# Placement of the residual-row sends to `xr` around the routing table and the first expert step

A Trainium2 kernel in Tile, reviewed for correctness before it was run.

## The reference

~~~python
import numpy as np
import jax
import jax.numpy as jnp
def _softmax(x, axis=-1):
    return jax.nn.softmax(x, axis=axis)
def _gelu(x):
    return jax.nn.gelu(x, approximate=True)
def _silu(x):
    return jax.nn.silu(x)
def _sigmoid(x):
    return jax.nn.sigmoid(x)
def _layernorm(x, axis=-1, eps=1e-05):
    m = jnp.mean(x, axis=axis, keepdims=True)
    v = jnp.var(x, axis=axis, keepdims=True)
    return (x - m) / jnp.sqrt(v + eps)
def _scatter_add(tgt, idx, src, axis=0):
    return tgt.at[idx].add(src)
def _segment_sum(src, seg, n):
    return jax.ops.segment_sum(src, seg, n)
kernel_name = 'mk_gnn_ffn_d1_gnn_r16_0338d9'
def setup_inputs(seed: int=0):
    np.random.seed(seed)
    _w = jnp.asarray
    def _rec_inputs():
        import jax
        import jax.numpy as jnp
        _gk = jax.random.key(seed)
        x = -0.000364 + 1 * jax.random.normal(jax.random.fold_in(_gk, 1), (625, 768), jnp.float32)
        src = jax.random.randint(jax.random.fold_in(_gk, 2), (20000,), 0, 625, jnp.int32)
        dst = jax.random.randint(jax.random.fold_in(_gk, 3), (20000,), 0, 625, jnp.int32)
        _o = jnp.argsort(dst, stable=True)
        src = src[_o]
        dst = dst[_o]
        return (x, src, dst)
    x, src, dst = _rec_inputs()
    def _L0_gnn_setup():
        import jax, jax.numpy as jnp
        import numpy as np
        N_NODES = 1250
        N_EDGES = 10000
        IN_DIM = 768
        HID = 256
        HEADS = 4
        OUT_DIM = 768
        LN_EPS = 1e-05
        def _add_self_loops(edge_index, n):
            loop = jnp.arange(n, dtype=edge_index.dtype)
            return jnp.concatenate([edge_index, jnp.stack([loop, loop])], axis=1)
        def gat_conv(x, edge_index, W, a_src, a_dst, bias, heads, out_ch, concat):
            n = x.shape[0]
            ei = _add_self_loops(edge_index, n)
            src, dst = (ei[0], ei[1])
            xl = (x @ W).reshape(n, heads, out_ch)
            alpha_src = jnp.einsum('nhc,hc->nh', xl, a_src)
            alpha_dst = jnp.einsum('nhc,hc->nh', xl, a_dst)
            e = jax.nn.leaky_relu(alpha_src[src] + alpha_dst[dst], 0.2)
            m = jax.ops.segment_max(e, dst, num_segments=n)
            e = jnp.exp(e - m[dst])
            s = jax.ops.segment_sum(e, dst, num_segments=n)
            alpha = e / (s[dst] + 1e-16)
            msg = xl[src] * alpha[:, :, None]
            out = jax.ops.segment_sum(msg, dst, num_segments=n)
            out = out.reshape(n, heads * out_ch) if concat else out.mean(axis=1)
            return out + bias
        def layer_norm(x, g, b):
            mu = jnp.mean(x, axis=-1, keepdims=True)
            var = jnp.var(x, axis=-1, keepdims=True)
            return (x - mu) * jax.lax.rsqrt(var + LN_EPS) * g + b
        key = jax.random.key(seed)
        ks = jax.random.split(key, 16)
        s = 0.02
        HC = HID * HEADS
        return {'x': jax.random.normal(ks[0], (N_NODES, IN_DIM), jnp.float32), 'edge_index': jax.random.randint(ks[1], (2, N_EDGES), 0, N_NODES, jnp.int64 if jax.config.jax_enable_x64 else jnp.int32), 'W1': jax.random.normal(ks[2], (IN_DIM, HC), jnp.float32) * s, 'a_src1': jax.random.normal(ks[3], (HEADS, HID), jnp.float32) * s, 'a_dst1': jax.random.normal(ks[4], (HEADS, HID), jnp.float32) * s, 'b1': jnp.zeros((HC,), jnp.float32), 'g1': jnp.ones((HC,), jnp.float32), 'be1': jnp.zeros((HC,), jnp.float32), 'Wr1': jax.random.normal(ks[5], (IN_DIM, HC), jnp.float32) * s, 'br1': jnp.zeros((HC,), jnp.float32), 'W2': jax.random.normal(ks[6], (HC, OUT_DIM), jnp.float32) * s, 'a_src2': jax.random.normal(ks[7], (1, OUT_DIM), jnp.float32) * s, 'a_dst2': jax.random.normal(ks[8], (1, OUT_DIM), jnp.float32) * s, 'b2': jnp.zeros((OUT_DIM,), jnp.float32), 'g2': jnp.ones((OUT_DIM,), jnp.float32), 'be2': jnp.zeros((OUT_DIM,), jnp.float32), 'Wr2': jax.random.normal(ks[9], (HC, OUT_DIM), jnp.float32) * s, 'br2': jnp.zeros((OUT_DIM,), jnp.float32)}
    _L0_gnn_all = _L0_gnn_setup()
    _L0_gnn_in = {k: v for k, v in _L0_gnn_all.items() if k in ('W1', 'a_src1', 'a_dst1', 'b1', 'g1', 'be1', 'Wr1', 'br1', 'W2', 'a_src2', 'a_dst2', 'b2', 'g2', 'be2', 'Wr2', 'br2')}
    del _L0_gnn_all
    def _L0_ffn_setup():
        import jax, jax.numpy as jnp
        import numpy as np
        B, T, D = (2, 1024, 768)
        H, HS = (12, 64)
        E, K = (8, 1)
        DF = 4 * D
        EPS = 1e-05
        def _ln(x, g, b):
            mu = jnp.mean(x, axis=-1, keepdims=True)
            var = jnp.mean(jnp.square(x - mu), axis=-1, keepdims=True)
            return (x - mu) * jax.lax.rsqrt(var + EPS) * g + b
        key = jax.random.key(seed)
        ks = jax.random.split(key, 12)
        s = 0.02
        return {'x': jax.random.normal(ks[0], (B, T, D), dtype=jnp.float32), 'ln1_g': jnp.ones((D,), jnp.float32), 'ln1_b': jnp.zeros((D,), jnp.float32), 'ln2_g': jnp.ones((D,), jnp.float32), 'ln2_b': jnp.zeros((D,), jnp.float32), 'Wq': jax.random.normal(ks[1], (H, D, HS), jnp.float32) * s, 'Wk': jax.random.normal(ks[2], (H, D, HS), jnp.float32) * s, 'Wv': jax.random.normal(ks[3], (H, D, HS), jnp.float32) * s, 'Wp': jax.random.normal(ks[4], (D, D), jnp.float32) * s, 'bp': jnp.zeros((D,), jnp.float32), 'Wg': jax.random.normal(ks[5], (D, E), jnp.float32) * s, 'W1': jax.random.normal(ks[6], (E, D, DF), jnp.float32) * s, 'b1': jnp.zeros((E, DF), jnp.float32), 'W2': jax.random.normal(ks[7], (E, DF, D), jnp.float32) * s, 'b2': jnp.zeros((E, D), jnp.float32)}
    _L0_ffn_all = _L0_ffn_setup()
    _L0_ffn_in = {k: v for k, v in _L0_ffn_all.items() if k in ('ln1_g', 'ln1_b', 'ln2_g', 'ln2_b', 'Wq', 'Wk', 'Wv', 'Wp', 'bp', 'Wg', 'W1', 'b1', 'W2', 'b2')}
    del _L0_ffn_all
    return {'x': x, 'src': src, 'dst': dst, 'L0_gnn_W1': _L0_gnn_in['W1'], 'L0_gnn_a_src1': _L0_gnn_in['a_src1'], 'L0_gnn_a_dst1': _L0_gnn_in['a_dst1'], 'L0_gnn_b1': _L0_gnn_in['b1'], 'L0_gnn_g1': _L0_gnn_in['g1'], 'L0_gnn_be1': _L0_gnn_in['be1'], 'L0_gnn_Wr1': _L0_gnn_in['Wr1'], 'L0_gnn_br1': _L0_gnn_in['br1'], 'L0_gnn_W2': _L0_gnn_in['W2'], 'L0_gnn_a_src2': _L0_gnn_in['a_src2'], 'L0_gnn_a_dst2': _L0_gnn_in['a_dst2'], 'L0_gnn_b2': _L0_gnn_in['b2'], 'L0_gnn_g2': _L0_gnn_in['g2'], 'L0_gnn_be2': _L0_gnn_in['be2'], 'L0_gnn_Wr2': _L0_gnn_in['Wr2'], 'L0_gnn_br2': _L0_gnn_in['br2'], 'L0_ffn_ln1_g': _L0_ffn_in['ln1_g'], 'L0_ffn_ln1_b': _L0_ffn_in['ln1_b'], 'L0_ffn_ln2_g': _L0_ffn_in['ln2_g'], 'L0_ffn_ln2_b': _L0_ffn_in['ln2_b'], 'L0_ffn_Wq': _L0_ffn_in['Wq'], 'L0_ffn_Wk': _L0_ffn_in['Wk'], 'L0_ffn_Wv': _L0_ffn_in['Wv'], 'L0_ffn_Wp': _L0_ffn_in['Wp'], 'L0_ffn_bp': _L0_ffn_in['bp'], 'L0_ffn_Wg': _L0_ffn_in['Wg'], 'L0_ffn_W1': _L0_ffn_in['W1'], 'L0_ffn_b1': _L0_ffn_in['b1'], 'L0_ffn_W2': _L0_ffn_in['W2'], 'L0_ffn_b2': _L0_ffn_in['b2']}
def reference(x, src, dst, L0_gnn_W1, L0_gnn_a_src1, L0_gnn_a_dst1, L0_gnn_b1, L0_gnn_g1, L0_gnn_be1, L0_gnn_Wr1, L0_gnn_br1, L0_gnn_W2, L0_gnn_a_src2, L0_gnn_a_dst2, L0_gnn_b2, L0_gnn_g2, L0_gnn_be2, L0_gnn_Wr2, L0_gnn_br2, L0_ffn_ln1_g, L0_ffn_ln1_b, L0_ffn_ln2_g, L0_ffn_ln2_b, L0_ffn_Wq, L0_ffn_Wk, L0_ffn_Wv, L0_ffn_Wp, L0_ffn_bp, L0_ffn_Wg, L0_ffn_W1, L0_ffn_b1, L0_ffn_W2, L0_ffn_b2):
    import jax
    import jax.numpy as jnp
    def _L0_gnn_ref(x, edge_index, W1, a_src1, a_dst1, b1, g1, be1, Wr1, br1, W2, a_src2, a_dst2, b2, g2, be2, Wr2, br2):
        import jax, jax.numpy as jnp
        import numpy as np
        N_NODES = 1250
        N_EDGES = 10000
        IN_DIM = 768
        HID = 256
        HEADS = 4
        OUT_DIM = 768
        LN_EPS = 1e-05
        def _add_self_loops(edge_index, n):
            loop = jnp.arange(n, dtype=edge_index.dtype)
            return jnp.concatenate([edge_index, jnp.stack([loop, loop])], axis=1)
        def gat_conv(x, edge_index, W, a_src, a_dst, bias, heads, out_ch, concat):
            n = x.shape[0]
            ei = _add_self_loops(edge_index, n)
            src, dst = (ei[0], ei[1])
            xl = (x @ W).reshape(n, heads, out_ch)
            alpha_src = jnp.einsum('nhc,hc->nh', xl, a_src)
            alpha_dst = jnp.einsum('nhc,hc->nh', xl, a_dst)
            e = jax.nn.leaky_relu(alpha_src[src] + alpha_dst[dst], 0.2)
            m = jax.ops.segment_max(e, dst, num_segments=n)
            e = jnp.exp(e - m[dst])
            s = jax.ops.segment_sum(e, dst, num_segments=n)
            alpha = e / (s[dst] + 1e-16)
            msg = xl[src] * alpha[:, :, None]
            out = jax.ops.segment_sum(msg, dst, num_segments=n)
            out = out.reshape(n, heads * out_ch) if concat else out.mean(axis=1)
            return out + bias
        def layer_norm(x, g, b):
            mu = jnp.mean(x, axis=-1, keepdims=True)
            var = jnp.var(x, axis=-1, keepdims=True)
            return (x - mu) * jax.lax.rsqrt(var + LN_EPS) * g + b
        h0 = x
        h = gat_conv(x, edge_index, W1, a_src1, a_dst1, b1, HEADS, HID, True)
        h = layer_norm(h, g1, be1)
        h = jax.nn.relu(h)
        h = h + (h0 @ Wr1 + br1)
        h1 = h
        h = gat_conv(h, edge_index, W2, a_src2, a_dst2, b2, 1, OUT_DIM, False)
        h = layer_norm(h, g2, be2)
        h = h + (h1 @ Wr2 + br2)
        return h
    def _L0_ffn_ref(x, ln1_g, ln1_b, ln2_g, ln2_b, Wq, Wk, Wv, Wp, bp, Wg, W1, b1, W2, b2):
        import jax, jax.numpy as jnp
        import numpy as np
        B, T, D = (2, 1024, 768)
        H, HS = (12, 64)
        E, K = (8, 1)
        DF = 4 * D
        EPS = 1e-05
        def _ln(x, g, b):
            mu = jnp.mean(x, axis=-1, keepdims=True)
            var = jnp.mean(jnp.square(x - mu), axis=-1, keepdims=True)
            return (x - mu) * jax.lax.rsqrt(var + EPS) * g + b
        b, t, d = x.shape
        h = _ln(x, ln1_g, ln1_b)
        q = jnp.einsum('btd,hds->bhts', h, Wq)
        k = jnp.einsum('btd,hds->bhts', h, Wk)
        v = jnp.einsum('btd,hds->bhts', h, Wv)
        scores = jnp.einsum('bhts,bhus->bhtu', q, k) * d ** (-0.5)
        causal = jnp.tril(jnp.ones((t, t), dtype=bool))
        scores = jnp.where(causal, scores, -jnp.inf)
        att = jax.nn.softmax(scores, axis=-1)
        out = jnp.einsum('bhtu,bhus->bhts', att, v)
        out = out.transpose(0, 2, 1, 3).reshape(b, t, d)
        x = x + out @ Wp + bp
        h2 = _ln(x, ln2_g, ln2_b).reshape(-1, d)
        gate_logits = h2 @ Wg
        w, sel = jax.lax.top_k(gate_logits, K)
        w = jax.nn.softmax(w.astype(jnp.float32), axis=-1).astype(x.dtype)
        n = h2.shape[0]
        combine = jnp.zeros((n, Wg.shape[1]), x.dtype).at[jnp.arange(n)[:, None], sel].add(w)
        hid = jax.nn.relu(jnp.einsum('nd,edf->enf', h2, W1) + b1[:, None, :])
        y = jnp.einsum('enf,efd->end', hid, W2) + b2[:, None, :]
        moe = jnp.einsum('ne,end->nd', combine, y)
        return x + moe.reshape(b, t, d)
    edge_index = jnp.stack([src, dst])
    x = x + _L0_gnn_ref(_layernorm(x, axis=-1), edge_index, L0_gnn_W1, L0_gnn_a_src1, L0_gnn_a_dst1, L0_gnn_b1, L0_gnn_g1, L0_gnn_be1, L0_gnn_Wr1, L0_gnn_br1, L0_gnn_W2, L0_gnn_a_src2, L0_gnn_a_dst2, L0_gnn_b2, L0_gnn_g2, L0_gnn_be2, L0_gnn_Wr2, L0_gnn_br2)
    x = x + _L0_ffn_ref(_layernorm(x, axis=-1)[None], L0_ffn_ln1_g, L0_ffn_ln1_b, L0_ffn_ln2_g, L0_ffn_ln2_b, L0_ffn_Wq, L0_ffn_Wk, L0_ffn_Wv, L0_ffn_Wp, L0_ffn_bp, L0_ffn_Wg, L0_ffn_W1, L0_ffn_b1, L0_ffn_W2, L0_ffn_b2)[0]
    return x
_drawn_inputs = setup_inputs
def setup_inputs(seed=0):
    import zlib
    import numpy as np
    out = dict(_drawn_inputs(seed))
    spreads = {'L0_gnn_b1': (0.0, 0.1),
     'L0_gnn_g1': (1.0, 0.2),
     'L0_gnn_be1': (0.0, 0.1),
     'L0_gnn_br1': (0.0, 0.1),
     'L0_gnn_b2': (0.0, 0.1),
     'L0_gnn_g2': (1.0, 0.2),
     'L0_gnn_be2': (0.0, 0.1),
     'L0_gnn_br2': (0.0, 0.1),
     'L0_ffn_ln1_g': (1.0, 0.2),
     'L0_ffn_ln1_b': (0.0, 0.1),
     'L0_ffn_ln2_g': (1.0, 0.2),
     'L0_ffn_ln2_b': (0.0, 0.1),
     'L0_ffn_bp': (0.0, 0.1),
     'L0_ffn_b1': (0.0, 0.269),
     'L0_ffn_b2': (0.0, 0.1)}
    factors = {'L0_ffn_Wq': 8.0, 'L0_ffn_Wk': 8.0, 'L0_gnn_a_dst2': 3.244}
    for name, (base, spread) in spreads.items():
        noise = np.random.default_rng([zlib.crc32(name.encode()), seed]).standard_normal(out[name].shape)
        drawn = base * np.exp(spread * noise) if base else spread * noise
        out[name] = jnp.asarray(drawn.astype(out[name].dtype))
    for name, factor in factors.items():
        out[name] = (out[name] * factor).astype(out[name].dtype)
    return out
~~~

## The kernel before

This version passed the check below.

Parts that the change does not touch are left out, as marked.

~~~python
from contextlib import ExitStack, nullcontext
import concourse.bass as bass
import concourse.tile as tile
from concourse import mybir
from concourse.bass import ds
from concourse.masks import make_identity
from concourse._compat import with_exitstack
F32 = mybir.dt.float32
F16 = mybir.dt.float16
BF16 = mybir.dt.bfloat16
I32 = mybir.dt.int32
U32 = mybir.dt.uint32
AF = mybir.ActivationFunctionType
OP = mybir.AluOpType
AX = mybir.AxisListType
PSUM = bass.MemoryType.PSUM
DRAM = bass.MemoryType.DRAM
N = 625
R = 125
T = N // R
XR = 120
D = 768
KD = D // 128
HC = 1024
KH = HC // 128
HEADS, HID = 4, 256
NE = 20000
EJ = NE // R
GJ = 4
G = EJ // GJ
GE = R * GJ
MAXIN = 126
SH = -(-N // 3)
FIELD = 256.0
SH2 = (N + 1) // 2
FIELD2 = 4096.0
PART = 16
ROUND = 12582912.0
H, HS = 12, 64
E, DF = 8, 3072
B = 128
NS = E + N // B
AHEAD = 24
WARM = 20
FILL = 28
SHUFFLE = (0, 3, 2, 4, 1, 5, 6, 7)
Q = 32
U = B // Q + 1
TA = 3
RE = 640
NR = E * RE + 2 * B
FC = 1024
NFC = DF // FC
NK = DF // 128
BH = E * NK // 2
BLK = FC // 128
NEG = -1.0e30
EPS = 1e-5
ORDER = mybir.DependencyInfo(mybir.DependencyClass.Sync, mybir.DependencyReason.DATA)
# ... lines 60 to 62 left out
def gnn_moe_kernel(ctx: ExitStack, tc: tile.TileContext, p, out):
    nc = tc.nc
    const = ctx.enter_context(tc.tile_pool(name="const", bufs=1))
    keep = ctx.enter_context(tc.tile_pool(name="keep", bufs=1))
    small = ctx.enter_context(tc.tile_pool(name="small", bufs=4))
    dram = ctx.enter_context(tc.tile_pool(name="dram", bufs=1, space=DRAM))
    early = ctx.enter_context(ExitStack())
    wp = early.enter_context(tc.tile_pool(name="wp", bufs=4))
    xg = dram.tile([NR, D], F32, name="xg")
    xr = dram.tile([NR, D + 1], F32, name="xr")
    xid_all = keep.tile([128, T, D + 1], F32, name="xid")
    xid = xid_all[:R]
    x = xid[:, :, :D]
    bT_all = keep.tile([128, E * NK], F32, name="bT_all")
    nc.gpsimd.iota(xid.bitcast(I32)[:, :, D:D + 1].rearrange("p t o -> p (t o)"),
                   pattern=[[R, T]], base=0, channel_multiplier=1)
    def wload(name, k, n, src):
        w = wp.tile([128, 3072], F32, tag="w", name=name)
# ... lines 81 to 90 left out
    ident = const.tile([128, 128], F32, name="ident")
    make_identity(nc, ident)
    eps = const.tile([128, 1], F32, name="eps")
    nc.vector.memset(eps, EPS)
    eps2 = const.tile([128, 1], F32, name="eps2")
    nc.vector.memset(eps2, EPS * EPS)
    nc.scalar.activation(small.tile([R, 1], F32, name="sd"), eps[:R], AF.Sqrt)
    before32 = const.tile([R, R], F32, name="before32")
# ... lines 99 to 101 left out
    before = const.tile([R, R], BF16, name="before")
    nc.vector.tensor_copy(before, before32)
    ones = const.tile([R, R], BF16, name="ones")
    nc.vector.memset(ones, 1.0)
    idr = ident[:R, :R]
    def norm_stats(a, n):
        st = small.tile([R, 2, 6], F32, name="st")
        for i in range(2):
            nc.vector.bn_stats(st[:, i, :], a[:, i * (n // 2):(i + 1) * (n // 2)])
        mv = small.tile([R, 2], F32, name="mv")
        nc.vector.bn_aggr(mv, st.rearrange("p a b -> p (a b)"))
        sd = small.tile([R, 1], F32, name="sd")
        nc.scalar.activation(sd, mv[:, 1:2], AF.Sqrt, bias=eps[:R])
        rs = small.tile([R, 1], F32, name="rstd")
# ... lines 116 to 126 left out
    with tc.tile_pool(name="gnn", bufs=1) as gp:
        C = gp.tile([R, T, N], F32, name="C")
        yT = gp.tile([128, T * D], F32, tag="yT", name="yT")[:, :KD * N]
        yT = yT.rearrange("p (k n) -> p k n", k=KD)
        xl = gp.tile([R, T, HC], F32, tag="xl", name="xl1")
        rows = gp.tile([R, HEADS, N], F32, tag="rows", name="rows1")
        al = gp.tile([R, 2, T, HEADS], F32, tag="al", name="al1")
        def load_bc(tag, v, n, eng=nc.gpsimd):
            b = gp.tile([B, D if tag == "bc4" else HC], F32, tag=tag, name=tag)
            eng.dma_start(b[:, :n], row_bcast(v, n))
            return b[:R, :n]
        def residual(t):
            pr = gp.tile([R, HC], F32, name="pr", bufs=3)
# ... lines 140 to 145 left out
        def raised(rows, al, t, h):
            z = gp.tile([R, N], F32, name="z", bufs=4)
# ... lines 148 to 154 left out
        with tc.tile_pool(name="oneh", bufs=12) as op_, \
                tc.tile_pool(name="cps", bufs=1, space=PSUM) as cps_, \
                tc.tile_pool(name="pps", bufs=3, space=PSUM) as pps:
            bb = []
            flat = op_.tile([2 * G, GE + MAXIN], F32, name="flat", bufs=1)
# ... lines 160 to 179 left out
            for i in range(2):
                bb.append(op_.tile([BH, 128], F32, name=f"bb{i}", bufs=1))
                nc.sync.dma_start(bb[i], p["L0_ffn_b1"].rearrange("e (k p) -> (e k) p", p=128)
                                  [i * BH:(i + 1) * BH, :])
            def etile(shape, name, dtype=F32):
                return op_.tile([R] + shape, dtype, name=name, bufs=1)
# ... lines 186 to 196 left out
            cps = cps_.tile([R, T, 512], F32, name="cps")
            counting = ExitStack()
            ah = counting.enter_context(tc.tile_pool(name="ahead", bufs=AHEAD))
# ... lines 200 to 206 left out
            def step(n, at, on_act):
                o = ah.tile([R, n], F16, name=f"step{n}", bufs=2 if n > R + SH else None)
# ... lines 209 to 213 left out
            def target(n, at, weight):
                o = ah.tile([R, n], F16, name=f"oh{n}", bufs=2 if n > R else None)
# ... lines 216 to 240 left out
            pt = pps.tile([128, 512], F32, tag="p1", name="pt")
# ... lines 242 to 245 left out
            pt0 = pps.tile([128, 512], F32, tag="p1", name="pt0")
# ... lines 247 to 257 left out
            def deviation(t):
                st = small.tile([R, 2, 6], F32, name="st")
                for i in range(2):
                    nc.vector.bn_stats(st[:, i, :], x[:, t, i * (D // 2):(i + 1) * (D // 2)])
                mv = small.tile([R, 2], F32, name="mv")
                nc.vector.bn_aggr(mv, st.rearrange("p a b -> p (a b)"))
                sd = small.tile([R, 1], F32, name="sd")
                nc.scalar.activation(sd, mv[:, 1:2], AF.Sqrt, bias=eps[:R])
                return mv, sd
            def normalized(t, mv, sd):
                rs = small.tile([R, 1], F32, name="rstd")
                nc.vector.reciprocal(rs, sd)
                y = op_.tile([R, D], F32, name="y", bufs=2)
# ... lines 271 to 277 left out
            tli = op_.tile([1, G], I32, name="tli", bufs=1)
# ... lines 279 to 296 left out
            def overlaps():
# ... lines 298 to 302 left out
                cnti = op_.tile([1, T - 1], I32, name="cnti", bufs=1)
# ... lines 304 to 314 left out
            oki = op_.tile([1, 1], I32, name="oki", bufs=1)
            def examine():
                nc.vector.tensor_copy(flat[:G, GE:], ahead)
                bad = op_.tile([G, 2], F32, name="bad", bufs=1)
                for i, (d, op) in enumerate(((1, OP.is_gt), (MAXIN, OP.is_equal))):
                    m = op_.tile([G, GE], F32, name="wrong", bufs=1)
# ... lines 321 to 323 left out
                one32 = op_.tile([G, 1], F32, name="one32", bufs=1)
                nc.vector.memset(one32, 1.0)
                ptot = pps.tile([128, 512], F32, tag="p1", name="ptot")
# ... lines 327 to 330 left out
            def turn_y(y, t):
# ... lines 332 to 335 left out
                for k in range(0, KD, 3):
                    tp = pps.tile([128, 4, 128], F32, tag="p1", name="tpy")
# ... lines 338 to 341 left out
            def project1(t, i, pp=None, c0=0, c1=KD):
                if pp is None:
                    pp = pps.tile([128, 512], F32, tag="p1", name="pp1")
# ... lines 345 to 350 left out
            def residual1(i):
                pp = pps.tile([128, 512], F32, tag="p1", name="ppr")
                o = res[0][1](i, pp)
                return lambda: nc.scalar.copy(o, pp[:R, :])
            def dots(t):
                for h in range(HEADS):
                    c = slice(h * HID, (h + 1) * HID)
                    for k, b in enumerate((bs, bd)):
                        junk = op_.tile([R, HID], F32, name="junk", bufs=2)
# ... lines 360 to 362 left out
            def spread(t):
                tp = pps.tile([128, 4, 128], F32, tag="p1", name="tpa1")
# ... lines 365 to 370 left out
            def expert_biases():
                tb = pps.tile([128, 512], F32, tag="p1", name="tb")
# ... lines 373 to 453 left out
            ah = counting.enter_context(tc.tile_pool(name="decode", bufs=T))
            def decode(t):
                s = ah.tile([R, SH + 1], F32, name="s")
                nc.scalar.copy(s, cps[:, t, :SH + 1])
                yield
                d = ah.tile([R, SH], F32, name="d")
# ... lines 460 to 473 left out
            def decode2(t):
                d = ah.tile([R, SH2], F32, name="d2", bufs=2)
                nc.scalar.copy(d, cps[:, t, 1:SH2 + 1])
                nc.vector.tensor_tensor(d, cps[:, t, :SH2], d, op=OP.subtract)
                hi = ah.tile([R, SH2], F32, name="hi2", bufs=2)
# ... lines 479 to 504 left out
            nc.scalar.activation(small.tile([R, 1], F32, name="sd"), eps[:R], AF.Exp)
# ... lines 506 to 533 left out
        sx = right.enter_context(tc.tile_pool(name="sx", bufs=1, side="right", reuse_waits="tile"))
        l1g = load_vector(sx.tile([B, D], F32, tag="xa", name="l1g"), p["L0_ffn_ln1_g"])
        l1b = load_vector(sx.tile([B, D + 1], F32, tag="ra", name="l1b")[:, :D], p["L0_ffn_ln1_b"])
        norms = keep.tile([R, T, 4], F32, name="norms")
        with tc.tile_pool(name="gw", bufs=2, reuse_waits="tile") as gw, \
                tc.tile_pool(name="gps", bufs=2, space=PSUM, reuse_waits="tile") as ps, \
                tc.tile_pool(name="hps", bufs=2, space=PSUM, reuse_waits="tile") as hps:
            def psum_half():
                return hps.tile([128, 512], F32, name="ph")
            def turn(dst, src, k, t):
                tp = ps.tile([128, 8, 128], F32, tag="p2", name="tp")
# ... lines 545 to 547 left out
            class Messages:
                def __init__(self, t, heads):
                    self.t, self.heads = t, heads
                    self.neg = gw.tile([R, N], F32, name="neg", bufs=1)
                    nc.vector.tensor_scalar(self.neg, C[:, t, :], 0.0, NEG, op0=OP.is_equal,
                                            op1=OP.mult)
                    self.tot = small.tile([R, HEADS], F32, name="tot")
                    self.z, self.zT, self.agg = {}, {}, None
                def peak(self, h, z):
                    m = small.tile([R, 2], F32, name="m")
# ... lines 558 to 570 left out
                def turn(self, h):
                    tp = ps.tile([128, 8, 128], F32, tag="p2", name="tpz")
# ... lines 573 to 575 left out
                    self.zT[h] = gw.tile([R, T, R], F32, name="zT")
                    nc.scalar.copy(self.zT[h], tp[:R, :T, :R])
                def gather(self, h, pieces, xl, tag="acc"):
                    if self.agg is None:
                        self.agg = ps.tile([128, 8, 128] if tag == "p2" else [128, 1024], F32,
# ... lines 581 to 588 left out
                def inverse(self):
                    inv = small.tile([R, HEADS], F32, name="inv")
# ... lines 591 to 600 left out
            h1T = gw.tile([128, KH, N], F32, name="h1T", bufs=1)
# ... lines 602 to 613 left out
            def messages(t, between=None):
# ... lines 615 to 617 left out
                for h in range(HEADS):
                    this.turn(h)
                    if then and t == 0 and h == 0:
                        with tc.issue_after(this.weighed.ins):
                            then.weigh(h, rows, al)
                    elif then:
# ... lines 624 to 631 left out
                hw = gw.tile([R, HC], F32, tag="hw", name="hw1")
# ... lines 633 to 639 left out
            def project(t):
# ... lines 641 to 646 left out
                for s, b in enumerate((as2, ad2)):
                    junk = gw.tile([R, HC], F32, tag="hw", name="junk")
# ... lines 649 to 662 left out
            xl2 = gp.tile([128, T * D], F32, tag="yT", name="xl2")[:R]
            xl2 = xl2.rearrange("p (t d) -> p t d", t=T)
            al2 = gp.tile([R, 2, T, HEADS], F32, name="al2")
# ... lines 666 to 670 left out
            nc.scalar.activation(small.tile([R, 1], F32, name="sd"), eps[:R], AF.Exp)
# ... lines 672 to 686 left out
            rows2 = gp.tile([R, HEADS, N], F32, tag="rows", name="rows2")
            tp = ps.tile([128, 8, 128], F32, tag="p2", name="tpa")
# ... lines 689 to 694 left out
            def finish2(t):
                m = msgs.pop(t)
                inv = m.inverse()
                hw = gw.tile([R, HC], F32, tag="hw", name="hw2")
# ... lines 699 to 704 left out
            def messages2(t):
# ... lines 706 to 709 left out
                msgs[t].gather(0, [(0, 0, 384), (512, 384, 384)], xl2, "p2" if t % 2 else "acc")
                with tc.issue_after(msgs[t].weighed.ins):
                    nc.vector.tensor_add(x[:, t, :], x[:, t, :], br2)
                finish2(t)
# ... lines 714 to 726 left out
    pos = [keep.tile([R, 1], I32, name=f"pos{t}") for t in range(T)]
    nblk = keep.tile([1, 1], I32, name="nblk")
    table = keep.tile([1, 2, NS + 1], I32, name="table")
    first = keep.tile([1, 1], I32, name="first")
    sxt = right.enter_context(tc.tile_pool(name="sxt", bufs=1, side="right", reuse_waits="tile"))
    xaT = sxt.tile([128, KD, B], F32, name="xaT")
    pool, SP, PE = mybir.EngineType.Pool, mybir.EngineType.SP, mybir.EngineType.PE
    rt = ctx.enter_context(ExitStack())
    ap = rt.enter_context(tc.tile_pool(name="rt", bufs=1, side="right", reuse_waits="tile"))
    with tc.tile_pool(name="att", bufs=1, reuse_waits="tile") as a1, \
            tc.tile_pool(name="aw", bufs=3, reuse_waits="tile") as aw, \
            tc.tile_pool(name="aps", bufs=2, space=PSUM, reuse_waits="tile") as ps:
        bp, l2g, l2b = (load_vector(ap.tile([B, D], F32, tag=n, name=n), p["L0_ffn_" + m])
                        for n, m in (("bp", "bp"), ("l2g", "ln2_g"), ("l2b", "ln2_b")))
        wg = ap.tile([128, KD, E], F32, name="wg")
        nc.gpsimd.dma_start(wg, p["L0_ffn_Wg"].rearrange("(k p) e -> p k e", p=128))
        zt = ap.tile([B, D + 1], F32, tag="zt", name="zt")
        nc.vector.memset(zt[:, :D], 0.0)
        nc.gpsimd.iota(zt.bitcast(I32)[:, D:D + 1], pattern=[[0, 1]], base=N, channel_multiplier=0)
        def head_weights(name, w, which=(0, 1)):
            got = []
            for i in which:
                t_ = wp.tile([128, 3072], F32, tag="w", name=f"{name}{i}")
# ... lines 750 to 756 left out
        def turn(dst, src, k, t):
            for a in range(0, k, 3):
                tp = ps.tile([128, 512], F32, tag="tp", name="tp")
# ... lines 760 to 764 left out
        xx = ap.tile([R, T, D], F32, name="xx")
        hT = ap.tile([128, KD, N], F32, tag="xT", name="hT")
# ... lines 767 to 770 left out
        def first_norm(t):
            st = small.tile([R, 2, 6], F32, name="st1")
# ... lines 773 to 779 left out
            hw = aw.tile([R, D], F32, tag="eT0" if t % 2 else "e", name="h", bufs=1)
# ... lines 781 to 788 left out
        xa = sx.tile([B, D], F32, tag="xa", name="xa")
        ra = sx.tile([B, D + 1], F32, tag="ra", name="ra")
        later = a1.tile([R, N], F32, name="later")
# ... lines 792 to 794 left out
        v = a1.tile([R, T, D], F32, name="v")
        w = head_weights("L0_ffn_Wv", p["L0_ffn_Wv"])
        for t in range(T):
            for i in range(2):
                pp = ps.tile([128, 512], F32, tag="p1", name="pv")
# ... lines 800 to 812 left out
        for i in range(2):
            wpj.append(a1.tile([128, KD, 384], F32, name=f"wpj{i}"))
# ... lines 815 to 817 left out
        for buf, w in ((xg, D), (xr, D + 1)):
            v_ = buf.rearrange("(p b) d -> p b d", b=nb)
            for b in range(0, nb, 8):
                n = min(8, nb - b)
                s = nc.sync.dma_start(v_[:, b:b + n, :], zt[:, None, :w].to_broadcast([B, n, w]))
                tc.add_manual_dep(s.ins, v_done.ins.name, ORDER)
        h2 = ap.tile([R, T, D], F32, tag="xT", name="h2")
        lg = ap.tile([R, T, E], F32, name="lg")
        aT = a1.tile([128, KD, N], F32, tag="aT", name="aT")
        qk = {}
        def queries_keys(j):
            i, c0 = j // 3, (j % 3) * 128
            qk[j] = [aw.tile([128, N], F32, name=n, bufs=2) for n in ("qT", "kT")]
            for dst, w, scale in ((qk[j][0], wq[i], D ** -0.5), (qk[j][1], wk[i], 1.0)):
                for a, b in ((0, SH2), (SH2, N)):
                    pp = ps.tile([128, 512], F32, tag="p1", name="pq")
# ... lines 834 to 848 left out
        def scores(j, part):
            bank = places(part, 512)
            qT, kT = qk[j]
            sc = [ps.tile([128, 1024], F32, tag="sc", name="sc")[:R] for h in range(2)]
# ... lines 853 to 861 left out
        def weigh(j, part, apart=False, sc=None):
# ... lines 863 to 865 left out
            e = aw.tile([R, 2, 8 * R], F32, tag="e", name="e", bufs=1)
            of = aw.tile([R, 3, T, 2], F32, name="of")
# ... lines 868 to 887 left out
        def turn_probs(j, part, tag, both=False):
            e, at = weights.pop((j, part)), places(part)
            blocks = [(t, h, u) for t in part for h in range(2) for u in range(t + 1)]
            eT = aw.tile([128, len(blocks), R], F32, tag=f"eT{tag}", name="eT", bufs=1)[:R]
            for k in range(0, len(blocks), 4):
                tp = ps.tile([128, 512], F32, tag="p1" if both and k >= 8 else "tp", name="tpe")
# ... lines 894 to 902 left out
        def mix(j, tiles, tag="p1"):
            for some in tiles:
                o = ps.tile([128, 512], F32, tag=tag, name="o")
# ... lines 906 to 915 left out
        def tile_turned(src, dst):
            for k in range(0, KD, 3):
                tp = ps.tile([128, 512], F32, tag="tp", name="tp")
# ... lines 919 to 923 left out
        def turn_rows(dst, src, ps, part, copy):
            k0, k1 = ((0, 4), (4, KD))[part]
            tp = ps.tile([128, 512], F32, tag="tp", name="tpx").rearrange("p (k r) -> p k r", k=4)
# ... lines 927 to 934 left out
        def project(t, i, cs, later=None):
            if cs[0] == 0:
                po[t, i] = (ps.tile([128, 1024], F32, tag="sc", name="po")[:, :512] if t == T - 1
                            else ps.tile([128, 512], F32, tag="p1", name="po"))
# ... lines 939 to 945 left out
        def collect(t, i):
            xv = xx[:, t, i * 384:(i + 1) * 384]
            nc.vector.tensor_add(xv, xv, po.pop((t, i))[:R, :384])
            if i == 0:
                stats[t] = small.tile([R, 2, 6], F32, name="st")
            nc.vector.bn_stats(stats[t][:, i, :], xv)
            if i == 1:
                mv = small.tile([R, 2], F32, name="mv")
                nc.vector.bn_aggr(mv, stats[t].rearrange("p a b -> p (a b)"))
                sd = small.tile([R, 1], F32, name="sd")
                nc.scalar.activation(sd, mv[:, 1:2], AF.Sqrt, bias=eps[:R])
                stats[t] = mv, sd
        def second_norm(t):
# ... lines 959 to 963 left out
            rs = small.tile([R, 1], F32, name="rstd")
# ... lines 965 to 967 left out
        def gate_turn(t):
            h2T = ap.tile([B, D + 1], F32, tag="zt", name="h2T")
            h2T = h2T[:, :KD * R].rearrange("p (k t) -> p k t", k=KD)
            h2Ts[t] = tile_turned(h2[:, t, :], h2T)
        def gate(t):
            h2T = h2Ts.pop(t)
            pl = ps.tile([128, 512], F32, tag="tp", name="pl")
# ... lines 975 to 979 left out
        ef = ap.tile([R, T], F32, name="ef")
        ei = ap.tile([R, T], I32, name="ei")
        oh = ap.tile([R, T, E], BF16, name="oh")
        io8 = ap.tile([R, E], F32, name="io8")
        nc.gpsimd.iota(io8, pattern=[[1, E]], base=0, channel_multiplier=0,
                       allow_small_or_imprecise_dtypes=True)
        origin = ap.tile([R, 1], F32, name="origin")
        def best(a):
            mx = small.tile([R, 8], F32, name="mx")
            nc.vector.max(mx, a)
            mi = small.tile([R, 8], U32, name="mi")
# ... lines 991 to 996 left out
        def choose_first():
            pc = ps.tile([128, 512], F32, tag="tp", name="pc")
            nc.tensor.matmul(pc[:R, :E], ones, oh[:, 0, :], start=True, stop=True)
            c0 = small.tile([R, E], F32, name="c0")
# ... lines 1001 to 1004 left out
        def scatter(buf, src, t):
# ... lines 1006 to 1008 left out
            for q in scatters.setdefault(id(buf), []):
                tc.declare_no_dep(s.ins, q.ins, reason="other rows")
            scatters[id(buf)].append(s)
        def send(t):
            pk = ps.tile([128, 512], F32, tag="tp", name="pk")
# ... lines 1014 to 1016 left out
            rank = small.tile([R, E], F32, name="rank")
            slot = small.tile([R, 1], F32, name="slot")
# ... lines 1019 to 1024 left out
        def add_sums(t):
            nc.vector.tensor_add(x[:, t, :], x[:, t, :], xx[:, t, :])
            nc.gpsimd.indirect_dma_start(
                out=xx[:, t, :], out_offset=None, in_=p["L0_ffn_b2"],
                in_offset=bass.IndirectOffsetOnAxis(ap=ei[:, t:t + 1], axis=0))
        def send_sums(t):
            nc.vector.tensor_add(x[:, t, :], x[:, t, :], xx[:, t, :])
            scatter(xr, xid[:, t, :], t)
# ... lines 1033 to 1038 left out
        for j in range(last):
            ahead = queries_keys(j + 1)
            done = weigh(j, wide)
            if j == 1:
                with tc.issue_after(done.ins):
                    for t in range(T):
                        normed(t)
# ... lines 1046 to 1108 left out
        gate_turn(3)
        for t in range(TA):
            add_sums(t)
        project(4, 1, most)
# ... lines 1113 to 1126 left out
    def piece(ew, l, c):
        (w2 if l else w1)[c] = ew.tile([128, FC // 128, D] if l else [128, KD, FC], F32,
# ... lines 1129 to 1139 left out
    ewa = ctx.enter_context(tc.tile_pool(name="ewa", bufs=1, reuse_waits="tile"))
    mw = ctx.enter_context(tc.tile_pool(name="mw", bufs=2, reuse_waits="tile"))
    sp = ctx.enter_context(tc.tile_pool(name="sps", bufs=2, space=PSUM, reuse_waits="tile"))
    routing = ctx.enter_context(ExitStack())
    ps = routing.enter_context(tc.tile_pool(name="rps", bufs=1, space=PSUM, reuse_waits="tile"))
# ... lines 1145 to 1148 left out
    hb = [mw.tile([128, 512], F32, name=f"hb{i}", bufs=1) for i in range(2)]
    hT = [mw.tile([128, 4, 128], F32, name=f"hT{c}", bufs=1) for c in range(2 * NFC)]
    pw = [sp.tile([128, 512], F32, name=f"pw{i}", bufs=1) for i in range(2)]
    rw = mw.tile([B, D + 1], F32, name="rw", bufs=1)
    iw, iq = (mw.tile([B, 1], I32, name=n, bufs=1) for n in ("iw", "iq"))
    def biases(e):
        bT = mw.tile([128, NK], F32, name="bT")
# ... lines 1156 to 1165 left out
    class Wide:
# ... lines 1167 to 1174 left out
        def into(self, c, copy=nc.vector.tensor_copy):
            M, P, C = self.M, self.P, self.C
            ph = sp.tile([128, 512], F32, name="ph")
# ... lines 1178 to 1188 left out
        def turn(self, c):
            M = self.M
            tp = sp.tile([128, 4, 128], F32, tag="tp", name="tph")
# ... lines 1192 to 1216 left out
                mm = self.into(c)
            return mm
        def end(self):
            n = self.n
            self.out_of(0)
            self.turn(n - 2)
            self.turn(n - 1)
            for c in range(1, n):
                mm = self.out_of(c)
            return mm
    def prepare(rows, idx, M):
        nc.vector.tensor_copy(idx[:M], rows.bitcast(I32)[:M, D:D + 1])
    def add_up(rows, py, M):
        P = B // M
        yv = rows[:M, :D].rearrange("p (i c) -> p i c", i=2)
        w = 384 * min(P, 4) // 4
        for i in range(2):
            for g in range(P):
                for cc in range(4 // P):
                    cs = slice(cc * w, (cc + 1) * w)
                    nc.vector.tensor_add(yv[:, i, cs], yv[:, i, cs], py[i][g * M:(g + 1) * M, cs])
    def scatter_out(rows, idx, M):
        return nc.gpsimd.indirect_dma_start(
            out=out, out_offset=bass.IndirectOffsetOnAxis(ap=idx[:M], axis=0),
            in_=rows[:M, :D], in_offset=None, bounds_check=N - 1, oob_is_err=False)
    def first_step(xT, bT, rows):
        wide = Wide(B, xT, bT)
        with tc.manual_schedule(engines={PE}):
            wide.into(0)
            begun = wide.into(1)
        yield begun
        with tc.manual_schedule(engines={PE}):
            wide.turn(0)
            wide.turn(1)
            yield wide.out_of(0)
        with tc.manual_schedule(engines={PE}):
            wide.into(2, nc.scalar.copy)
            wide.into(3, nc.scalar.copy)
            wide.turn(2)
            wide.out_of(1)
            for c in range(2, wide.n):
                if c + 2 < wide.n:
                    wide.into(c + 2)
                if c + 1 < wide.n:
                    wide.turn(c + 1)
                wide.out_of(c)
        with tc.issue_after(wide.copied.ins):
            turn_next()
            prepare(rows, iw, B)
        add_up(rows, pw, B)
        scatter_out(rows, iw, B)
        yield wide.made
    first_a = nc.values_load(first[0:1, 0:1], engines=[mybir.EngineType.DVE], min_val=0, max_val=E - 1)
    bT, _ = biases(first_a)
    step_a = first_step(xaT, bT, ra)
    begun = next(step_a)
    with tc.issue_after(begun.ins):
        for t in range(TA, T - 1):
            send(t)
            add_sums(t)
        gate_turn(T - 1)
        gate(T - 1)
    with tc.issue_after(next(step_a).ins):
        send(T - 1)
        add_sums(T - 1)
        for t in range(TA):
            send_sums(t)
    pc = ps.tile([128, 512], F32, tag="p1", name="cnt")
    for i, n in ((0, T), (1, TA)):
        for s in range(n):
            nc.tensor.matmul(pc[:1, i * E:(i + 1) * E], ones[:, :1], oh[:, s, :], start=(s == 0),
                             stop=(s == n - 1))
    def row8(name, *shape, tag=None):
        return ap.tile([1, *shape], F32, name=name, tag=tag or name)
    def iota(name, pattern, *shape, base=0):
        a = row8(name, *shape)
        nc.gpsimd.iota(a, pattern=pattern, base=base, channel_multiplier=0,
                       allow_small_or_imprecise_dtypes=True)
        return a
    v = nc.vector
    rank_at = row8("rank_at", E, E)
    for i, r in enumerate(SHUFFLE):
        nc.gpsimd.memset(rank_at[:, i, :], float(r))
    down8 = iota("down8", [[-1, E]], E, base=E - 1)
    is_first = row8("is_first", E)
    v.tensor_scalar(is_first, io8[0:1, :], origin[0:1, :], None, op0=OP.is_equal)
    top = row8("top", E)
    v.scalar_tensor_tensor(top, is_first, float(8 * N), down8, op0=OP.mult, op1=OP.add)
    cnt = row8("cnt", 2, E)
    v.tensor_copy(cnt, pc[:1, :2 * E].rearrange("p (i e) -> p i e", i=2))
    key = row8("key", E)
    v.scalar_tensor_tensor(key, cnt[:, 0, :], 8.0, top, op0=OP.mult, op1=OP.add)
    above = row8("above", E, E)
    v.tensor_tensor(above, key[:, None, :].to_broadcast([1, E, E]),
                    key[:, :, None].to_broadcast([1, E, E]), op=OP.is_gt)
    rank = row8("rank", E)
    v.tensor_reduce(rank, above, AX.X, OP.add)
    v.tensor_tensor(above, rank[:, None, :].to_broadcast([1, E, E]), rank_at, op=OP.is_equal)
    mine = row8("mine8", 3, E)
    numbers = io8[0:1, :]
    v.tensor_scalar(cnt[:, 1, :], cnt[:, 1, :], float(B), None, op0=OP.min)
    v.tensor_mul(cnt[:, 1, :], cnt[:, 1, :], is_first)
    v.tensor_sub(cnt[:, 0, :], cnt[:, 0, :], cnt[:, 1, :])
    for i, a in enumerate((cnt[:, 0, :], numbers, cnt[:, 1, :])):
        m = row8(f"of{i}", E, E, tag="of")
        v.tensor_mul(m, above, a[:, None, :].to_broadcast([1, E, E]))
        v.tensor_reduce(mine[:, i, :], m, AX.X, OP.add)
    left, number, done = (mine[:, i, :] for i in range(3))
    kinds = row8("kinds", 4, E)
    units, size, n_first, odd = (kinds[:, i, :] for i in range(4))
    v.tensor_scalar(units, left, 1.0 / Q, 31.0 / 64, op0=OP.mult, op1=OP.add)
    v.tensor_scalar(units, units, ROUND, -ROUND, op0=OP.add, op1=OP.add)
    v.tensor_scalar(size, units, 0.25, 0.125, op0=OP.mult, op1=OP.add)
    v.tensor_scalar(size, size, ROUND, -ROUND, op0=OP.add, op1=OP.add)
    v.tensor_scalar(odd, units, 1.0, None, op0=OP.min)
    v.tensor_tensor(size, size, odd, op=OP.max)
    v.scalar_tensor_tensor(n_first, size, -4.0, units, op0=OP.mult, op1=OP.add)
    v.tensor_scalar(odd, n_first, 0.5, -0.25, op0=OP.mult, op1=OP.add)
    v.tensor_scalar(odd, odd, ROUND, -ROUND, op0=OP.add, op1=OP.add)
    v.scalar_tensor_tensor(odd, odd, -2.0, n_first, op0=OP.mult, op1=OP.add)
    inc = [size]
    for i in range(3):
        s = 1 << i
        a = row8(f"inc{i}", E)
        v.tensor_copy(a[:, :s], inc[-1][:, :s])
        v.tensor_add(a[:, s:], inc[-1][:, s:], inc[-1][:, :E - s])
        inc.append(a)
    inc = inc[-1]
    base = row8("base", E)
    v.tensor_sub(base, inc, size)
    v.scalar_tensor_tensor(done, number, float(RE), done, op0=OP.mult, op1=OP.add)
    v.tensor_copy(nblk, inc[:, E - 1:E])
    ios = iota("ios", [[1, NS], [0, E]], NS, E)
    ioe = iota("ioe", [[0, NS], [1, E]], NS, E)
    sel = row8("sel", NS, E)
    v.tensor_tensor(sel, inc[:, None, :].to_broadcast([1, NS, E]), ios, op=OP.is_le)
    tabf = row8("tabf", 4, NS + 1)
    v.memset(tabf, 0.0)
    who = row8("who", NS)
    v.tensor_reduce(who, sel, AX.X, OP.add)
    real = row8("real", NS)
    v.tensor_scalar(real, who, float(E), None, op0=OP.is_lt)
    v.tensor_scalar_min(who, who, float(E - 1))
    v.tensor_tensor(sel, ioe, who[:, :, None].to_broadcast([1, NS, E]), op=OP.is_equal)
    its = row8("its", 5, NS)
    for i, a in enumerate((base, n_first, odd, number, done)):
        m = row8(f"its{i}", NS, E, tag="itsof")
        v.tensor_mul(m, sel, a[:, None, :].to_broadcast([1, NS, E]))
        v.tensor_reduce(its[:, i, :], m, AX.X, OP.add)
    begin, n_first, odd, its_number, from_row = (its[:, i, :] for i in range(5))
    loc = row8("loc", 3, NS)
    at, u, w_ = (loc[:, i, :] for i in range(3))
    v.tensor_sub(at, ios[:, :, 0], begin)
    v.scalar_tensor_tensor(u, who, 0.0, real, op0=OP.is_gt, op1=OP.mult)
    v.scalar_tensor_tensor(tabf[:, 1, :NS], at, 0.0, u, op0=OP.is_equal, op1=OP.mult)
    v.scalar_tensor_tensor(u, at, 0.0, n_first, op0=OP.is_equal, op1=OP.mult)
    v.scalar_tensor_tensor(tabf[:, 2, :NS], u, 4.0, real, op0=OP.add, op1=OP.mult)
    v.scalar_tensor_tensor(u, at, 4.0, n_first, op0=OP.mult, op1=OP.add)
    v.scalar_tensor_tensor(u, at, 0.0, u, op0=OP.is_gt, op1=OP.mult)
    v.scalar_tensor_tensor(w_, at, 0.0, odd, op0=OP.is_equal, op1=OP.mult)
    v.tensor_add(u, u, w_)
    v.scalar_tensor_tensor(at, u, float(Q), from_row, op0=OP.mult, op1=OP.add)
    v.tensor_scalar(tabf[:, 3, :NS], at, float(NR - U * Q), None, op0=OP.min)
    a = tabf[:, 0, :]
    v.scalar_tensor_tensor(a[:, :NS], its_number, 2.0, tabf[:, 1, :NS], op0=OP.mult, op1=OP.add)
    w = tabf[:, 2, :NS]
    v.scalar_tensor_tensor(w, a[:, 1:], 8.0, w, op0=OP.mult, op1=OP.add)
    v.scalar_tensor_tensor(w, a[:, :NS], 128.0, w, op0=OP.mult, op1=OP.add)
    tabled = v.tensor_copy(table, tabf[:, 2:, :])
    rt.close()
    ewb = ctx.enter_context(tc.tile_pool(name="ewb", bufs=1, reuse_waits="tile"))
    loads = []
    for l, c in ((0, 1), (1, 1), (0, 2), (1, 2)):
        piece(ewb, l, c)
        loads += load_piece(first_e, l, c)
    first_load = loads[-1]
    def behind(s, first):
        tc.add_manual_dep(s.ins, first.ins.name, ORDER)
    free = xid_all.rearrange("p t d -> p (t d)")
    xb = free[:, :U * Q * KD].rearrange("p (b c) -> p b c", b=U)
    xT = free[:, U * Q * KD:2 * U * Q * KD].rearrange("p (k r) -> p k r", k=KD)
    def unit(w, b):
        return (w if b == 0 else (w + 2) >> 2 if b < 3 else w >> 2) & 1
    def rows_in(row, w=None):
        rows = xg[ds(row, U * Q), :].rearrange("(b r) (q c) -> b q r c", r=Q, q=4)
        for b in range(U):
            cond = {} if w is None else dict(cond=unit(w, b))
            nc.gpsimd.dma_start(xb[:, b, :], rows[b], **cond)
    def turn_next():
        return nc.vector.transpose(xT.rearrange("p j (b r) -> p b j r", r=Q),
                                   xb.rearrange("p b (r j) -> p b j r", r=Q))
    row_0 = nc.values_load(table[0:1, 1, 0:1], engines=[pool], min_val=0, max_val=NR - U * Q)
    rows_in(row_0)
    nc.gpsimd.dma_start(ra, xr[ds(first_e * RE + Q, B), :])
    with tc.issue_after(tabled.ins):
        for t in range(TA, T):
            send_sums(t)
    first_made, = step_a
    right.close()
    routing.close()
    sp2 = ctx.enter_context(tc.tile_pool(name="sp2", bufs=1, space=PSUM, reuse_waits="tile"))
    pq = [sp2.tile([128, 512], F32, name=f"pq{i}") for i in range(2)]
    mq = ctx.enter_context(tc.tile_pool(name="mq", bufs=1, reuse_waits="tile"))
    rq = mq.tile([2 * Q, D + 1], F32, name="rq")
    nc.vector.memset(rq, 0.0)
    idle = mq.tile([1, 8], F32, name="idle")
    rs = mq.tile([2 * Q, 2, 384], F32, name="rs")
    hq = mq.tile([128, NK, Q], F32, name="hq")
    def narrow(bT, *then):
        def into(c):
            ph = sp.tile([128, 4, 128], F32, tag="tp", name="phq").rearrange("p a b -> p (a b)")[:, :BLK * Q]
            w = w1[c].rearrange("p k (j g r) -> p k j g r", g=4, r=Q)
            v = ph.rearrange("p (j r) -> p j r", r=Q)
            for k in range(KD):
                for g in range(4):
                    nc.tensor.matmul(v[g * Q:(g + 1) * Q], xT[:, k, :Q], w[:, k, :, g],
                                     start=(k == 0), stop=(k == KD - 1))
            turned = nc.vector.transpose(hq[:, c * BLK:(c + 1) * BLK], v)
            for j in range(c * BLK, (c + 1) * BLK):
                nc.scalar.activation(hq[:, j, :], hq[:, j, :], AF.Relu, bias=bT[:, j:j + 1])
            return turned
        with tc.manual_schedule(engines={PE}):
            for c in range(NFC):
                turned = into(c)
        load_first(*then)
        with tc.manual_schedule(engines={PE}):
            order = [(c, j, i) for c in range(NFC) for j in range(0, BLK, 4) for i in range(2)]
            for c, j, i in sorted(order, key=lambda o: o[0] and 1 + o[2]):
                for g in range(4):
                    nc.tensor.matmul(
                        pq[i][g * Q:(g + 1) * Q, :384], hq[:, c * BLK + j + g, :],
                        w2[c][:, j + g, i * 384:(i + 1) * 384], start=(c == 0 and j == 0),
                        stop=(c == NFC - 1 and j == BLK - 4))
        with tc.issue_after(turned.ins):
            prepare(rq, iq, Q)
        yq = rq[:, :D].rearrange("p (i c) -> p i c", i=2)
        for i in range(2):
            nc.vector.tensor_add(rs[:, i, :], yq[:, i, :], pq[i][:2 * Q, :384])
            nc.vector.tensor_add(rs[:, i, :], rs[:, i, :], pq[i][2 * Q:, :384])
            nc.vector.tensor_add(yq[:Q, i, :], rs[:Q, i, :], rs[Q:, i, :])
    def word(i, *engines):
        return nc.values_load(table[0:1, 0, ds(i, 1)], min_val=0, max_val=2047,
                              **(dict(engines=engines) if engines else {}))
    word_0 = word(0, SP)
    load_first((word_0 >> 8) & 7, (word_0 >> 7) & 1)
    n_blk = nc.values_load(nblk[0:1, 0:1], min_val=1, max_val=NS)
    load_second((word_0 >> 8) & 7, (word_0 >> 7) & 1)
    sp_order.close()
    with tc.For_i(0, n_blk, 1, iteration_sync="reg_based") as i:
        w = word(i)
        then = (w >> 4) & 7, (w >> 3) & 1
        row, row_next = (nc.values_load(table[0:1, 1, ds(k, 1)], engines=[pool], min_val=0,
                                        max_val=NR - U * Q) for k in (i, i + 1))
        nc.gpsimd.dma_start(rq[:Q], xr[ds(row, Q), :], cond=unit(w, 0))
        for b in (1, 3):
            s = nc.gpsimd.dma_start(rw[(b - 1) * Q:(b + 1) * Q], xr[ds(row + b * Q, 2 * Q), :],
                                    cond=unit(w, b))
            behind(s, loads[b - 1])
        rows_in(row_next, word(i + 1, pool))
        bT, s = biases((w >> 8) & 7)
        behind(s, first_load)
        of = {M: Wide(M, xT[:, :, Q:Q + M], bT) for M in (64, B)}
# ... lines 1479 to 1491 left out
        def scatter_narrow(*others):
            s = scatter_out(rq, iq, Q)
            for o in others:
                tc.declare_no_dep(s.ins, o.ins, reason="other rows")
            behind(s, first_load)
        def finish(M):
# ... lines 1498 to 1514 left out
_INS = [
# ... lines 1516 to 1521 left out
def kernel(**inputs):
# ... lines 1523 to 1529 left out
    for name in _INS:
        a = _np.ascontiguousarray(inputs[name])
        arrays[f"in_{name}_dram"] = a
        args[name] = nc.dram_tensor(f"in_{name}_dram", a.shape, _mybir.dt.from_np(a.dtype),
                                    kind="ExternalInput").ap()
    out = nc.dram_tensor("out_0_dram", (N, D), F32, kind="ExternalOutput").ap()
# ... lines 1536 to 1540 left out
~~~

## The change

The kernel adds the gathered expert bias to each node tile's residual and scatters the rows to `xr`, from which the expert steps fetch them. The five sends had been split, three during the first expert step and two after the routing table. The new version issues all five together after `tabled`, so that the vector engine reaches the routing table sooner. The sends come before `rows_in(row_0)`, which reuses the residual buffer, and before the load of `ra`.

~~~diff
--- before.py
+++ after.py
@@ -1278,10 +1278,8 @@
         gate(T - 1)
     with tc.issue_after(next(step_a).ins):
         send(T - 1)
         add_sums(T - 1)
-        for t in range(TA):
-            send_sums(t)
     pc = ps.tile([128, 512], F32, tag="p1", name="cnt")
     for i, n in ((0, T), (1, TA)):
         for s in range(n):
             nc.tensor.matmul(pc[:1, i * E:(i + 1) * E], ones[:, :1], oh[:, s, :], start=(s == 0),
@@ -1405,13 +1403,13 @@
     def turn_next():
         return nc.vector.transpose(xT.rearrange("p j (b r) -> p b j r", r=Q),
                                    xb.rearrange("p b (r j) -> p b j r", r=Q))
     row_0 = nc.values_load(table[0:1, 1, 0:1], engines=[pool], min_val=0, max_val=NR - U * Q)
+    with tc.issue_after(tabled.ins):
+        for t in range(T):
+            send_sums(t)
     rows_in(row_0)
     nc.gpsimd.dma_start(ra, xr[ds(first_e * RE + Q, B), :])
-    with tc.issue_after(tabled.ins):
-        for t in range(TA, T):
-            send_sums(t)
     first_made, = step_a
     right.close()
     routing.close()
     sp2 = ctx.enter_context(tc.tile_pool(name="sp2", bufs=1, space=PSUM, reuse_waits="tile"))
~~~

## The check

The check is the build for the chip, then a run in the instruction-level simulator with its race detector on. The run must end, and the outputs must be finite and agree with the reference within bounds. The ways it can end:

A. it passes
B. a data race: two accesses to the same memory (SBUF, PSUM or DRAM) that nothing orders, a PSUM bank conflict among them
C. a semaphore race: a wait that different increments can meet, or an increment or clear that is not ordered with a wait and can change what the wait sees
D. deadlock or hang: instructions wait on each other for ever, whether the build finds the cycle, the simulator stops, or the run times out
E. NaN or inf turns up in an output or on the way
F. wrong values: finite, but they differ from the reference by more than the check allows
G. a read of memory that was never written or still holds another tile's data, or an access out of bounds
H. the build refuses the kernel: no space, an operand or instruction that the hardware rules do not allow, or a check of the builder such as low-precision accumulation
I. the chip stops the program with an error

## The review, before the run

**Alias of `xid_all` (highest risk).** `xb = free[:, :U * Q * KD]` covers floats 0..959 of a partition, and `xT` covers 960..1919. Each tile of `xid` takes 769 floats, so `xb` lies over tiles 0 and 1, and `xT` over tiles 1 and 2.
- `send_sums(0..2)` must therefore be traced before `rows_in(row_0)` writes `xb` and before `turn_next()` writes `xT`. The change moves the whole send loop above `rows_in(row_0)`. `turn_next()` is traced later still, in `first_made, = step_a`.
- All of these are views of one tile, so the write-after-read waits come from tracked overlap. Had the loop stayed below `rows_in`, tiles 0 and 1 would have been destroyed.

**`xx` after `rt.close()`.** `send_sums` reads `xx`, whose pool is already closed, and `ewb` then takes 96 KiB that very likely covers it.
- The passing version already reads `xx[:, 3]` and `xx[:, 4]` after the close. The release belongs to the whole tile and depends on all its accessors.
- The last reader is still `send_sums(4)` after `tabled`. The `ewb` loads wait for the same event as before.

**Deadlock.** The chain is `tabled` → five adds on the vector engine → scatters → `rows_in` → `turn_next`.
- `tabled` needs `pc`, `oh`, `origin` and constants, and none of these needs an `ewb` piece.
- `wide.into(2)` and later calls need `ewb`, hence the adds, and the adds need nothing from them.
- The old `issue_after(next(step_a).ins)` constrained that matmul's engine, so removing vector and Pool work from the block drops no needed edge. `next(step_a)` is still called there.

**`xr` ordering.** Scatters to one buffer are declared independent (`reason="other rows"`), so `ra` must wait for all five writers.
- The old `ra` load already waited for three such writers, and the `xa` gather and `rows_in` rely on the same tracking for `xg`.
- The Trainium skill's DMA page says that a shared queue does not order dependent DMAs. The waits must therefore come from this tracking, and nothing in the change removes it.

**Contents of `ra` (the place that deserves the least trust).** Before, `ra` was read ahead of the scatters of tiles 3 and 4. Slots past the first expert's count in the first `TA` tiles then held index `N` and were dropped by `bounds_check=N - 1`. Now those slots may hold real rows.
- If that count is at least 128 of 375, `ra` is identical to before.
- If it is, say, 100, up to 28 rows carry real indices while `xaT` holds zeros for them. The first step then writes finite but wrong rows to `out`.
- The table still counts only `done = min(count, B)`, and `left` is the rest. The loop starts at `number * RE + done`, processes those rows again from correct `xg` and `xr`, and overwrites `out` without accumulating.
- The later write must be ordered. The wide path reuses `iw`, which the first scatter reads as its index. The narrow path has the tracked write-after-write on `out`. The first step's scatter is not kept in any variable, so it cannot be among the `others` given to `declare_no_dep`.
- The final values are right either way.

**`x` and `xx` between the old and the new place.** The table section writes only `row8` tiles, `pc`, `nblk` and `table`. It does not write `x`, `xx`, `pos` or `xid`. The names it binds (`v`, `w`, `a`, `u`, `at`, `rank`, `base` among them) are not used by `send_sums`.

**Counts.** `add_sums` still runs once per tile: 0..2 earlier, 3 in the first block, 4 in the second. `send_sums` runs for 0..4 once each.

**Registers.** `row_0` is loaded on Pool before the sends and used after them. The scatters do not touch it.

**Space, PSUM, dtypes, numerics.** No tile, bank, shape or dtype changes. Each row receives the same adds in the same order.

**Semaphores.** No hand-written wait is added. Five scatters close together, followed by the `rows_in` copies, put more unordered Pool DMAs in flight, all with generated waits.

Chances: A 0.87, B 0.03, C 0.01, D 0.03, E 0.005, F 0.03, G 0.015, H 0.01, I 0.00.

Forecast: A

## The result

The version passed the check. It also gave the right result on a Trainium2 chip.

## An earlier try

An earlier version of this change produced NaN or inf:

~~~text
output 0 (625, 768): relative error nan (under 2e-2 is asked for); farthest at (0, 0): nan for -2.4382429122924805; 96000 of 480000 elements are not finite
~~~

From that version to this one:

~~~diff
--- before.py
+++ after.py
@@ -1398,22 +1398,22 @@
     def rows_in(row, w=None):
         rows = xg[ds(row, U * Q), :].rearrange("(b r) (q c) -> b q r c", r=Q, q=4)
         for b in range(U):
             cond = {} if w is None else dict(cond=unit(w, b))
             nc.gpsimd.dma_start(xb[:, b, :], rows[b], **cond)
     def turn_next():
         return nc.vector.transpose(xT.rearrange("p j (b r) -> p b j r", r=Q),
                                    xb.rearrange("p b (r j) -> p b j r", r=Q))
     row_0 = nc.values_load(table[0:1, 1, 0:1], engines=[pool], min_val=0, max_val=NR - U * Q)
-    rows_in(row_0)
     with tc.issue_after(tabled.ins):
         for t in range(T):
             send_sums(t)
+    rows_in(row_0)
     nc.gpsimd.dma_start(ra, xr[ds(first_e * RE + Q, B), :])
     first_made, = step_a
     right.close()
     routing.close()
     sp2 = ctx.enter_context(tc.tile_pool(name="sp2", bufs=1, space=PSUM, reuse_waits="tile"))
     pq = [sp2.tile([128, 512], F32, name=f"pq{i}") for i in range(2)]
     mq = ctx.enter_context(tc.tile_pool(name="mq", bufs=1, reuse_waits="tile"))
     rq = mq.tile([2 * Q, D + 1], F32, name="rq")
     nc.vector.memset(rq, 0.0)
~~~

## Which parts matter

Each of these was run through the same check:

- the change without its part at lines 1282 to 1283 (from `for t in range(TA):`) of the kernel before: gave wrong values ("output 0 (625, 768): relative error 2.955e-02 (under 2e-2 is asked for); farthest at (195, 682): 1.5458261966705322 for 1.1783397197723389")
- the change without its part at lines 1409 to 1413 (from `rows_in(row_0)`) of the kernel before: produced NaN or inf ("output 0 (625, 768): relative error nan (under 2e-2 is asked for); farthest at (0, 0): nan for -2.4382429122924805; 288000 of 480000 elements are not finite")

## Why

The move rests on three things: position relative to the buffer reuse, one send per tile, and tracked waits around the scatters.

**Position relative to `rows_in(row_0)`.** With `U` 5, `Q` 32 and `KD` 6, `xb = free[:, :U * Q * KD]` takes floats 0 to 959 of each partition.
- Each tile of `xid` takes 769 floats. Tile 0 (0 to 768, its node index at 768) therefore lies wholly under `xb`, and so do the first 191 columns of tile 1.
- The sends now stand above `rows_in(row_0)`. They read the residuals first, and the gather into `xb` becomes a later write to a tile they access.

The earlier try decides this. It differed only in having `rows_in(row_0)` above the sends, and 96000 elements were not finite. That is 125 × 768, exactly one tile of rows.
- The code suggests how. The index column of tile 0 was overwritten with expert-input floats. Read as integers, such bits are mostly out of range.
- `bounds_check=N - 1, oob_is_err=False` then drops the row, and `out` is never written there, which the simulator shows as NaN.
- The printed place (0, 0) lies in tile 0. The report does not list the other rows.
- In tile 1 only data columns lie under `xb`, so the expected damage there is finite and a non-finite count would not show it.

**`turn_next()`.** `xT` covers floats 960 to 1919, over tiles 1 and 2. `turn_next()` is traced at `first_made, = step_a`, after the sends, and reads what `rows_in` loaded.

**One send per tile.** `send_sums` adds `xx` into `x` and is not idempotent.
- With the early loop kept beside the late `for t in range(T):`, tiles 0 to 2 are sent twice and the gathered `L0_ffn_b2` row is added twice. The run gave relative error 2.955e-02. The farthest element, in row 195 of tile 1, is off by about 0.367, a size that a bias of spread 0.1 can reach.
- With the early loop removed and the late one left at `range(TA, T)`, tiles 0 to 2 are never sent. The run gave 288000 non-finite elements, which is 375 × 768. Slots of `xr` that were not sent keep index `N`, so the scatter to `out` drops them.

Both halves of the edit are therefore needed.

**`xr` before `ra`.** The load of `ra` follows all five scatters in the code. The scatters are declared independent of one another only, so the load keeps its tracked dependence on each. The run with the late loop left in its old place did read `ra` ahead of the only sends it made, those of tiles 3 and 4, but tiles 0 to 2 were never sent there, so it does not test this order by itself.

**`xx` and the expert weights.** `send_sums` reads `xx` after `rt.close()`. The earlier version already did so for tiles 3 and 4, and `send_sums(T - 1)` after `tabled` was already the last reader. Nothing shown lets `tabled` depend on the `ewb` loads, so no cycle arises, and the build found none.

**Not settled.** `ra` may now hold real rows of tiles 3 and 4 whose inputs are missing from `xaT`. The argument that the loop writes those rows again holds on the printed lines. The first expert's count is not printed, so this case may never have occurred in the run. Nothing shows whether `ewb` really takes the bytes of `xx`, nor what the move does to the running time.

## On a chip

The version also gave the right result on a Trainium2 chip, so little is left open for these inputs. By the Trainium skill's DMA page, two DMAs on one queue are not ordered without a wait on the first one's completion, so the scatter to `xr` followed by the load of `ra` rests on the generated waits at every run. Inputs where the first expert has fewer than 128 tokens in the first three tiles are not known to have been tried.

## The review in hindsight

The forecast A was right. The step that decided it was laying `xb` and `xT` over the 769-float tiles of `xid` and then comparing the places of the sends and `rows_in(row_0)`. The sentence "Had the loop stayed below `rows_in`, tiles 0 and 1 would have been destroyed" names the fault of the earlier try. The count "`send_sums` runs for 0..4 once each" covers both runs with a part left out.

Two details were loose. "`send_sums(0..2)` must therefore be traced before `rows_in(row_0)` writes `xb` and before `turn_next()` writes `xT`" puts both limits on all three tiles. Tile 2 lies outside `xb`, so of these two limits it needs just the one on `turn_next()`. "Destroyed" also blurs two kinds of damage: tile 0 loses its index, so its rows can go unwritten, while tile 1 loses 191 data columns and keeps its index. The 96000 non-finite elements, one tile and not two, fit that difference.

The place given the least trust, the contents of `ra`, was argued to a close from the table code. The runs neither confirm nor test it.

## What to carry to other kernels

When work is moved later in a kernel, list every tile it reads and find the first later write to the same bytes of that tile through any view; the move must stop above that write. Generated waits follow the order in which the code states the accesses, so a read placed after the overwriting load gets the new data, as the earlier try did. When a loop is split or merged between two places, count how often each trip runs: here a missing send left rows unwritten, and a doubled one added a bias twice. A non-finite count divided by the row length can show how many rows were lost, and so how many tiles; which ones must come from the places and the code.
